# A change to a kernel

A Trainium2 kernel in raw Bass. Each change is traced through the code before it is run; then its result is given, and at the end why.

## The inputs

From the reference program:

~~~python
kernel_name = 'mk_recurrent_d2_jaxref_r8_56ee85'
~~~

The reference program's inputs, by name, type and shape:

~~~text
L0_attn_x: float32 [4, 1024, 128]
L0_attn_Wq: float32 [128, 128]
L0_attn_Wk: float32 [128, 128]
L0_attn_Wv: float32 [128, 128]
L0_attn_Wproj: float32 [128, 128]
L0_attn_lq1: float32 [8]
L0_attn_lk1: float32 [8]
L0_attn_lq2: float32 [8]
L0_attn_lk2: float32 [8]
L0_ffn_w_gate: float32 [352, 128]
L0_ffn_w_up: float32 [352, 128]
L0_ffn_w_down: float32 [128, 352]
L1_attn_Wq: float32 [128, 128]
L1_attn_Wk: float32 [128, 128]
L1_attn_Wv: float32 [128, 128]
L1_attn_Wo: float32 [128, 128]
L1_attn_norm_const: float32 [1, 16, 1, 1]
L1_ffn_wg: float32 [8, 128]
L1_ffn_w1: float32 [8, 256, 128]
L1_ffn_w3: float32 [8, 256, 128]
L1_ffn_w2: float32 [8, 128, 256]
~~~

## The kernel

This version passes the check below. Parts that the changes do not touch are left out, as marked.

~~~python
import math
from contextlib import ExitStack, contextmanager
import numpy as np
import concourse.bass as bass
from concourse import mybir
F32 = mybir.dt.float32
F16 = mybir.dt.float16
U32 = mybir.dt.uint32
ALU = mybir.AluOpType
ACT = mybir.ActivationFunctionType
AX = mybir.AxisListType
ds = bass.ds
P = 128
BATCH, T, C = 4, 1024, 128
TILES = BATCH * T // P
GT = 4
GROUPS = TILES // GT
GN = GT * P
HEADS0 = 8
SUB = 2 * HEADS0
HD = 8
QUADS = 4
RB = P // QUADS
KB = T // P
QC = 512
NQC = T // QC
INNER = 352
BLK = 16
ICH = [(0, 128), (128, 128), (256, 96)]
HEADS1 = 16
EXPERTS, EI = 8, 256
SETS, SET = 2, BATCH // 2
SLOTS = (SET * 2 * T + EXPERTS * (P - 1)) // P
ROW = C + 1
BODY = 6
TRIO = BODY // 2
BODIES = SETS * SLOTS // BODY
SOON = 3
SPARE = BODY * P
ROUND_MAGIC = 1.5 * 2.0 ** 23
LAMBDA_INIT = 0.8 - 0.6 * math.exp(-0.3 * 4)
RMS_EPS = float(np.finfo(np.float32).eps)
LN_EPS = 1e-5
FP4_MAGIC = 2.0 ** 22
FP4_SHRINK = 1.0 - 2.0 ** -22
MAGNITUDE_BITS = 0x7FFFFFFF
class Memory:
    pass
def bcast(ap, axis, n):
    wide = ap.unsqueeze(axis)
    shape = list(wide.shape)
    shape[axis] = n
    return wide.broadcast_to(shape)
def once(eng, sem, count):
    if not (isinstance(count, int) and count <= 0):
        eng.wait_ge(sem, count)
@contextmanager
def phase(nc, label):
    sems = []
    with ExitStack() as ctx:
        def sb(name, cols, dt=F32):
            return ctx.enter_context(nc.sbuf_tensor(f"{label}_{name}", [P, cols], dt))[:, :]
        def bank(name, banks=1, dt=F32):
            return ctx.enter_context(nc.psum_tensor(f"{label}_{name}", [P, banks * (512 if dt == F32 else 1024)], dt))[:, :]
        def sem(name):
            sems.append(nc.alloc_semaphore(name=f"{label}_{name}"))
            return sems[-1]
        yield sb, bank, sem
        nc.clear_and_free_semaphores(sems)
        nc.all_engine_barrier()
def load_x(eng, io, m, b):
    src = io["L0_attn_x"].rearrange("b (t p) c -> b p t c", p=P)[b]
    return eng.dma_start(m.x[:, b * T:(b + 1) * T].rearrange("p (t c) -> p t c", c=C), src)
def setup_phase(nc, io, m):
    with phase(nc, "setup") as (sb, bank, sem), ExitStack() as ctx:
# ... lines 76 to 91 left out
        def _(act):
# ... lines 93 to 103 left out
            nc.scalar.activation(ndiv, nsig, ACT.Exp, scale=-math.log(T)).then_inc(act_small, 1)
            act.wait_ge(x_in, 16)
        @block.gpsimd
        def _(pool):
# ... lines 108 to 110 left out
            nc.gpsimd.affine_select(out=m.ident, in_=m.ident, compare_op=ALU.not_equal, fill=1.0, base=0,
                                    pattern=[[-1, P]], channel_multiplier=1).then_inc(ident_made, 1)
            heads = m.block_mask.rearrange("p (h d) -> p h d", d=HD)
            nc.gpsimd.affine_select(out=heads, in_=heads, compare_op=ALU.is_ge, fill=0.0, base=0,
                                    pattern=[[-HD, HEADS1], [0, HD]], channel_multiplier=1).then_inc(const_made, 1)
            pool.wait_ge(const_made, 3)
            nc.gpsimd.affine_select(out=heads, in_=heads, compare_op=ALU.is_ge, fill=0.0, base=HD - 1,
                                    pattern=[[HD, HEADS1], [0, HD]], channel_multiplier=-1).then_inc(const_made, 1)
# ... lines 119 to 155 left out
def project_phase(nc, io, m):
    with phase(nc, "project") as (sb, bank, sem), ExitStack() as ctx:
# ... lines 158 to 160 left out
        xn = [sb(f"xn{i}", GN) for i in range(2)]
# ... lines 162 to 177 left out
        x_in, fp4_in, late_in = [sem(f"x_in{b}") for b in range(1, BATCH)], sem("fp4_in"), sem("late_weights_in")
# ... lines 179 to 202 left out
        def run(eng, body, after=lambda u: None):
# ... lines 204 to 208 left out
            with eng.Fori(0, GROUPS // 2 - 2) as it:
# ... lines 210 to 216 left out
        def _(dve):
            def body(a, b, c, d):
# ... lines 219 to 222 left out
                if a:
                    g, odd = a
                    once(dve, normed, g)
                    if isinstance(g, int) and g == 2:
                        for seq in range(1, BATCH):
                            dve.wait_ge(x_in[seq - 1], 16)
                    for j in range(GT):
                        ins = nc.vector.bn_stats(stats[:, 6 * j:6 * j + 6], m.x[:, ds(g * GN + j * P, P)])
# ... lines 231 to 236 left out
                if c:
# ... lines 238 to 240 left out
                    once(dve, k_low, g)
# ... lines 242 to 248 left out
                if a:
# ... lines 250 to 253 left out
                    once(dve, xn_saved[odd], (g - odd) * 8)
                    once(dve, x_turned, g - 1)
                    for j in range(GT):
                        ins = nc.vector.tensor_scalar(xn[odd][:, j * P:(j + 1) * P], m.x[:, ds(g * GN + j * P, P)],
# ... lines 258 to 299 left out
        def _(sp):
# ... lines 301 to 305 left out
            for seq in range(1, BATCH):
# ... lines 307 to 309 left out
            with sp.Fori(0, GROUPS // 2) as it:
                for half in range(2):
                    sp.wait_ge(normed, 2 * it + half + 1)
                    sp.dma_start(m.xn[:, ds((2 * it + half) * GN, GN)], xn[half]).then_inc(xn_saved[half], 16)
# ... lines 314 to 327 left out
        def _(act):
            def keep(group, q):
                g, odd = group
                act.wait_ge(qk_turned[q], g + 1)
                dst = m.qk[:, ds((g - odd) * (QUADS * T) + q * 2 * T, 2 * T)].rearrange("p (w n) -> p w n", w=2)
                nc.scalar.activation(dst[:, :, odd * GN:(odd + 1) * GN], ps_turn[q % 2].rearrange("p (w n) -> p w n", w=2),
                                     ACT.Copy).then_inc(qk_kept[q], 1)
            def body(a, b, c, d):
# ... lines 336 to 340 left out
                if b:
                    g, odd = b
                    for h in range(2):
# ... lines 344 to 347 left out
                        dst = m.v[:, ds((g - odd) * (T // 2), T)].rearrange("p (q t d) -> p t q d", q=QUADS, d=RB)
# ... lines 349 to 379 left out
        def _(pe):
            def turn_quads(group, quads):
                g, odd = group
                for q in quads:
                    if q >= 2:
                        pe.wait_ge(qk_kept[q - 2], g + 1)
                    else:
                        once(pe, qk_kept[q + 2], g)
# ... lines 388 to 392 left out
            def body(a, b, c, d):
                if b:
                    g, odd = b
                    pe.wait_ge(xt_kept, g + 1)
                    for h in range(2):
                        once(pe, half_normed[h], g)
                        once(pe, v_kept[h], g)
# ... lines 400 to 408 left out
                if a:
                    g, odd = a
                    pe.wait_ge(normed, g + 1)
                    once(pe, xt_kept, g)
                    for j in range(GT):
                        ins = nc.tensor.transpose(ps_xt[:, j * P:(j + 1) * P], xn[odd][:, j * P:(j + 1) * P], m.ident)
# ... lines 415 to 417 left out
            def after(u):
# ... lines 419 to 422 left out
                for j in {0: (0, 1), GROUPS: (2, 3, 4)}.get(u, ()):
                    once(pe, w_kept, j)
# ... lines 425 to 438 left out
def fp4_part(nc, dve, part, src, buf, out, floor, steps, count):
# ... lines 440 to 452 left out
    if part == 2:
        dve.wait_ge(steps[3], count)
        nc.vector.tensor_scalar(power.bitcast(U32), out.bitcast(U32), MAGNITUDE_BITS, None, ALU.bitwise_and).then_inc(steps[4], 1)
# ... lines 456 to 463 left out
def attention_phase(nc, io, m):
    with phase(nc, "attend") as (sb, bank, sem), ExitStack() as ctx:
        ITER = BATCH * QUADS // 2
# ... lines 467 to 469 left out
        qk_slot = [sb(f"qk_slot{i}", 2 * T, F16) for i in range(2)]
# ... lines 471 to 483 left out
        zeros = sb("zeros", TRIO * ROW)
# ... lines 485 to 514 left out
        def run(eng, place):
# ... lines 516 to 521 left out
            with eng.Fori(1, ITER - 1) as it:
# ... lines 523 to 528 left out
        def _(sp):
            for slot in range(2):
                sp.dma_start(qk_slot[slot], m.qk[:, slot * 2 * T:(slot + 1) * 2 * T]).then_inc(qk_staged[slot], 16)
            nat = m.w13_in.rearrange("p (e w i h) -> p e w i h", e=EXPERTS, w=2, h=P)
# ... lines 533 to 536 left out
            sp.dma_start(m.wg_in[0:EXPERTS, :], io["L1_ffn_wg"]).then_inc(w_in, 16)
            sp.wait_ge(zero_made, 1)
            blank = m.slots.rearrange("(a p r) c -> a p (r c)", p=P, r=TRIO)
            for a in range(SETS * SLOTS // TRIO):
                sp.dma_start(blank[a], zeros).then_inc(slots_blank, 16)
            with sp.Fori(0, ITER - 1) as it:
                for slot in range(2):
                    sp.wait_ge(s_made[NS - 1], 2 * it + slot + 1)
                    sp.dma_start(qk_slot[slot], m.qk[:, ds((2 * it + slot + 2) * 2 * T, 2 * T)]).then_inc(qk_staged[slot], 16)
            for slot in range(2):
                sp.wait_ge(qk_staged[slot], 16 * ITER)
            sp.wait_ge(slots_blank, 16 * SETS * SLOTS // TRIO)
            sp.wait_ge(w_in, 16 * 5)
        @block.gpsimd
        def _(pool):
            def stage_v(w, slot):
                src = m.v[:, ds(w * KB * RB, KB * RB)].rearrange("p (j h d) -> p j h d", h=2, d=2 * HD)
# ... lines 554 to 559 left out
            def square_heads(it):
                once(pool, head_var_made, it)
                pool.wait_ge(head_centred, it + 1)
                ao = m.ao[:, ds(it * AO, AO)]
                nc.gpsimd.tensor_tensor(head_sq, ao, ao, ALU.mult).then_inc(head_squared, 1)
            def quad(w, slot, last=False, heads_of=None):
                for n, (qc, _, _, edge) in enumerate(BLOCKS):
                    if n == LAST[0] + 2 and heads_of is not None:
                        square_heads(heads_of)
                    if n == LAST[0] + 1 and not last:
                        once(pool, pv_made[NB - 1], w)
# ... lines 571 to 578 left out
            nc.gpsimd.affine_select(out=causal, in_=causal, compare_op=ALU.is_ge, fill=0.0, base=0,
                                    pattern=[[1, P]], channel_multiplier=-1).then_inc(v_blank, 1)
# ... lines 581 to 586 left out
            with pool.Fori(1, ITER - 1) as it:
# ... lines 588 to 593 left out
        def _(act):
            def place(it, n):
                if n < STEPS:
# ... lines 597 to 601 left out
                    else:
                        once(act, pv_made[(NS + k - PROBS) // 2], w)
# ... lines 604 to 614 left out
        def _(dve):
            def keep_o(w, qc):
                dve.wait_ge(pv_made[LAST[qc]], w + 1)
                once(dve, o_turned[qc], w)
                nc.vector.tensor_copy(o_t[qc], ps_o).then_inc(o_kept[qc], 1)
            def join_o(w, qc):
# ... lines 621 to 630 left out
                dst = m.ao[:, ds(w * KB * RB + qc * QT * RB, QT * RB)].rearrange("p (q d) -> p q d", d=2 * HD)
                nc.vector.tensor_tensor(dst, pair[:, :, 0], pair[:, :, 1], ALU.add).then_inc(o_joined[qc], 1)
            def round_x(it, part):
                ins = fp4_part(nc, dve, part, m.xn[:, ds(it * GN, GN)], x_buf, xq, 1e-12, xq_step, it + 1)
                if part == 3:
                    ins.then_inc(xq_made, 1)
            def place(it, n):
# ... lines 638 to 643 left out
                ao = m.ao[:, ds(it * AO, AO)].rearrange("p (n d) -> p n d", d=2 * HD)
# ... lines 645 to 651 left out
                if n == LATE:
                    dve.wait_ge(head_squared, it + 1)
                    nc.vector.tensor_reduce(m.head_var[:, ds(it * NH, NH)], head_sq.rearrange("p (n d) -> p n d", d=2 * HD),
# ... lines 655 to 682 left out
                if (i := tile_at(n, 24)) is not None:
                    dve.wait_ge(ty_made, 4 * it + i + 1)
                    nc.vector.scalar_tensor_tensor(out=m.g0[:, ds(it * GN + i * P, P)], in0=ty, scalar=1.0, in1=ps_x[:, 0:P],
# ... lines 686 to 690 left out
        def _(pe):
            def scores(w, it, slot, k):
# ... lines 693 to 697 left out
                else:
                    once(pe, exp_made[NS + k - 2], w)
                for s in range(2):
                    rows = slice(RB * (2 * (k % 2) + s), RB * (2 * (k % 2) + s + 1))
                    ins = nc.tensor.matmul(ps_s[k % 2][:, s * QC:(s + 1) * QC - off], qk_slot[slot][rows, T + j * P:T + (j + 1) * P],
                                           qk_slot[slot][rows, qc * QC + off:(qc + 1) * QC], start=True, stop=True)
                ins.then_inc(s_made[k], 1)
            def values(w, it, slot, n):
# ... lines 706 to 708 left out
                if j == 0:
                    if qc >= 1:
                        pe.wait_ge(o_kept[qc - 1], w + 1)
                    else:
                        once(pe, o_kept[NQC - 1], w)
# ... lines 714 to 722 left out
            def place(it, n):
# ... lines 724 to 736 left out
                if (i := tile_at(n, 4)) is not None:
                    if i == 0:
                        pe.wait_ge(xq_made, it + 1)
                    once(pe, u_made, 4 * it + i)
# ... lines 741 to 745 left out
                if (i := tile_at(n, 8)) is not None:
                    once(pe, h_made, 4 * it + i)
                    nc.tensor.matmul(ps_up[:, 0:INNER], xq_t[i % 2], m.gu_w[:, INNER:2 * INNER], start=True,
                                     stop=True).then_inc(up_made, 1)
                if (i := tile_at(n, 19)) is not None:
# ... lines 751 to 753 left out
                    else:
                        once(pe, o_joined[1], 2 * it)
# ... lines 756 to 766 left out
def load_tiles(sp, m, b, i):
    src = m.slots.rearrange("(n j p) c -> n p j c", j=TRIO, p=P)[ds(2 * b + i, 1)]
    return sp.dma_start(m.x_pairs[i].rearrange("p (j c) -> p j c", c=ROW), src.rearrange("a p j c -> (a p) j c"))
def scatter_rows(pool, m, rows, scattered):
    for t, c in rows:
        g, j = divmod(t, SET * T // P)
        pool.indirect_dma_start(m.slots, bass.IndirectOffsetOnAxis(m.slot_index[g][c][:, j:j + 1], 0),
                                m.rows[c][:, t * ROW:(t + 1) * ROW], None).then_inc(scattered, 16)
def linear_phase(nc, io, m):
    with phase(nc, "linear") as (sb, bank, sem), ExitStack() as ctx:
        TB = T // P
# ... lines 778 to 781 left out
        hdev, hrstd = sb("head_dev", BATCH * NH), sb("head_rstd", NH)
        y, y_t = sb("head_normed", T), sb("head_turned", T)
        prod = sb("gated", T)
        stats, moments, sdev, rstd, pad = (sb(n, c) for n, c in (
            ("stats", TB * 6), ("moments", TB * 2), ("sdev", TB), ("rstd", TB), ("pad", 1)))
        xt = sb("xn1_turned", T)
        qk_sq = sb("qk_square", HT * 2 * C)
        qk = sb("qk1", TB * 2 * C)
        v, q_t = sb("v1", T), sb("q1_turned", T)
        nsum, nroot, nrec = (sb(n, HT * 2 * HEADS1) for n in ("norm_sum", "norm_root", "norm_rec"))
        kv, kvo = sb("kv_masked", P), sb("kv_out", P)
        LG, SG, TS = TB * EXPERTS, SET * TB * EXPERTS, SET * TB
        order, logit, rest = (sb(n, LG) for n in ("expert_order", "logits", "logits_rest"))
        hot1, hot2, place = (sb(n, SG) for n in ("first_hot", "second_hot", "place"))
        hot = sb("hot", SG + EXPERTS, F16)
        top1, top2, code = sb("top1", TB), sb("top2", TB), sb("code", TB)
        before, earlier = sb("tokens_before", P), sb("experts_before", EXPERTS * EXPERTS)
        before16, ones16 = sb("tokens_before16", P, F16), sb("ones16", P, F16)
        tile_no, tile_nof = sb("tile_number_int", SLOTS * EXPERTS, U32), sb("tile_number", SLOTS * EXPERTS)
        tile_sel, tile_exp = sb("tile_select", SLOTS * EXPERTS), sb("tile_expert", SETS * SLOTS)
        count, n_tiles, lead, first, end = (sb(n, c) for n, c in (
            ("count", EXPERTS), ("expert_tiles", EXPERTS), ("lead", EXPERTS * EXPERTS), ("first_tile", EXPERTS),
            ("end_tile", EXPERTS)))
        digit, word, carry = sb("digit", SETS * SLOTS), sb("body_word", BODIES), sb("carried_word", BODIES)
        after = sb("next_expert", BODIES, U32)
        slot1, slot2 = sb("slot1", TS), sb("slot2", TS)
        w2_in = sb("w2_in", EXPERTS * EI)
# ... lines 809 to 830 left out
        grid = lambda x: x.rearrange("p (t e) -> p t e", e=EXPERTS)
# ... lines 832 to 834 left out
        batch = lambda x, u: x[:, u * T:(u + 1) * T]
# ... lines 836 to 838 left out
        w13 = m.w13.rearrange("p (e c) -> p e c", c=2 * EI)
        w2 = m.w2.rearrange("p (e c) -> p e c", c=EI)
        turns = []
        for e in range(EXPERTS):
            turns.append(([m.w13_in[:, (4 * e + i) * P:(4 * e + i + 1) * P] for i in range(4)], w13[:, e]))
        for e in range(0, EXPERTS, 2):
            turns.append(([w2_in[:, (2 * e + i) * P:(2 * e + i + 1) * P] for i in range(4)],
                          m.w2[:, e * EI:(e + 2) * EI]))
        def run(eng, turn):
            for u in range(BATCH):
                turn(u, heads=u + 2 < BATCH, tokens=u + 1 < BATCH, result=u >= 1)
        def bank_pair(part):
            return c4[:, (part % 2) * HT:(part % 2 + 1) * HT]
        turns.append(([m.wg_in[0:EXPERTS, :]], m.wg))
        block = ctx.enter_context(nc.Block())
        @block.sync
        def _(sp):
            sp.dma_start(w2_in.rearrange("p (e i) -> p e i", i=EI),
                         io["L1_ffn_w2"].rearrange("e h i -> h e i")).then_inc(w2_loaded, 16)
            rows = [m.rows[c].rearrange("p (t c) -> p t c", c=ROW) for c in range(2)]
            for u in range(BATCH):
                for h in range(2):
                    sp.wait_ge(normed[h], u + 1)
                once(sp, row_copied, 16 * u)
                sp.dma_start(rows[1][:, u * TB:(u + 1) * TB, 0:C],
                             rows[0][:, u * TB:(u + 1) * TB, 0:C]).then_inc(row_copied, 16)
            sp.wait_ge(row_copied, 16 * BATCH)
# ... lines 866 to 871 left out
        def _(dve):
            def head_norm(u):
                dve.wait_ge(hdev_made, 1)
                once(dve, head_normed, u)
                nc.vector.reciprocal(hrstd, hdev[:, u * NH:(u + 1) * NH]).then_inc(hrstd_made, 1)
                dve.wait_ge(hrstd_made, u + 1)
                once(dve, y_turned, u)
# ... lines 879 to 887 left out
            def stat(u):
                dve.wait_ge(x1_made, u + 1)
                for j in range(TB):
                    ins = nc.vector.bn_stats(stats[:, 6 * j:6 * j + 6], m.x[:, u * T + j * P:u * T + (j + 1) * P])
# ... lines 892 to 897 left out
            def norm(u):
# ... lines 899 to 901 left out
                for h in range(2):
                    for j in half(h):
                        ins = nc.vector.tensor_scalar(token(u * TB + j), m.x[:, u * T + j * P:u * T + (j + 1) * P],
# ... lines 905 to 909 left out
            def first_choice(u):
# ... lines 911 to 913 left out
                then(nc.vector.tensor_tensor(grid(of_set(hot1, u)), grid(logit), bcast(top1, 2, EXPERTS), ALU.is_equal), u, 2)
                then(nc.vector.tensor_tensor(of_set(hot1, u), of_set(hot1, u), order, ALU.mult), u, 3)
                then(nc.vector.tensor_reduce(code, grid(of_set(hot1, u)), AX.X, ALU.max), u, 4)
                then(nc.vector.tensor_tensor(grid(of_set(hot1, u)), grid(order), bcast(code, 2, EXPERTS), ALU.is_equal), u, 5)
            def second_logits(u):
# ... lines 919 to 921 left out
                then(nc.vector.tensor_tensor(grid(of_set(hot2, u)), grid(rest), bcast(top2, 2, EXPERTS), ALU.is_equal), u, 8)
            def second_choice(u):
                then(nc.vector.tensor_tensor(of_set(hot2, u), of_set(hot2, u), order, ALU.mult), u, 9)
                then(nc.vector.tensor_reduce(code, grid(of_set(hot2, u)), AX.X, ALU.max), u, 10)
                then(nc.vector.tensor_tensor(grid(of_set(hot2, u)), grid(order), bcast(code, 2, EXPERTS), ALU.is_equal), u, 11)
# ... lines 927 to 930 left out
            def norm_qk(u, part):
# ... lines 932 to 936 left out
                if part == 0:
                    once(dve, q_turned, u)
# ... lines 939 to 946 left out
            def place_pairs(g):
                dve.wait_ge(rank_made, g + 1)
                then(nc.vector.tensor_scalar(n_tiles, ps_b[:, 512 + SG:512 + SG + EXPERTS], P / 2 - 0.5, 1.0 / P, ALU.add, ALU.mult), g, 12)
                then(nc.vector.tensor_scalar(n_tiles, n_tiles, ROUND_MAGIC, ROUND_MAGIC, ALU.add, ALU.subtract), g, 13)
                by8 = lambda x: x.rearrange("p (a b) -> p a b", b=EXPERTS)
                then(nc.vector.tensor_tensor(by8(lead), by8(earlier), bcast(n_tiles, 1, EXPERTS), ALU.mult), g, 14)
# ... lines 953 to 957 left out
                nc.vector.tensor_tensor(by8(tile_sel), by8(tile_nof), bcast(end, 1, SLOTS), ALU.is_ge)
                then(nc.vector.tensor_tensor(hot2, hot2, place, ALU.mult), g, 17)
                nc.vector.tensor_reduce(slot1, grid(hot1), AX.X, ALU.add)
                nc.vector.tensor_reduce(tile_exp[:, g * SLOTS:(g + 1) * SLOTS], by8(tile_sel), AX.X, ALU.add)
                then(nc.vector.tensor_reduce(slot2, grid(hot2), AX.X, ALU.add), g, 18)
                for c, slot in enumerate((slot1, slot2)):
                    ins = nc.vector.tensor_scalar(m.slot_index[g][c], slot, float(g * SLOTS * P), None, ALU.add)
                ins.then_inc(index_made, 1)
            def spell_bodies():
                nc.vector.scalar_tensor_tensor(out=tile_exp, in0=tile_exp, scalar=EXPERTS - 1.0, in1=digit, op0=ALU.min,
                                               op1=ALU.mult).then_inc(words_made, 1)
                dve.wait_ge(words_made, 1)
                by_body = tile_exp.rearrange("p (b s) -> p b s", s=BODY)
                nc.vector.tensor_reduce(word, by_body, AX.X, ALU.add)
                nc.vector.tensor_tensor(carry, by_body[:, :, BODY - 2], by_body[:, :, BODY - 1], ALU.add).then_inc(words_made, 1)
                dve.wait_ge(words_made, 2)
                nc.vector.tensor_scalar(word, word, float(EXPERTS ** 2), None, ALU.mult).then_inc(words_made, 1)
                dve.wait_ge(words_made, 3)
                nc.vector.scalar_tensor_tensor(out=word[:, 1:BODIES], in0=carry[:, 0:BODIES - 1], scalar=float(EXPERTS) ** (2 - BODY),
                                               in1=word[:, 1:BODIES], op0=ALU.mult, op1=ALU.add).then_inc(words_made, 1)
                dve.wait_ge(words_made, 4)
                nc.vector.tensor_copy(m.body_experts, word)
                nc.vector.tensor_copy(after[:, 0:BODIES - 1], by_body[:, 1:BODIES, 0]).then_inc(words_made, 1)
                dve.wait_ge(words_made, 5)
                nc.vector.tensor_scalar(after, after, 3 * (BODY + 2), None, ALU.logical_shift_left).then_inc(words_made, 1)
                dve.wait_ge(words_made, 6)
                nc.vector.tensor_tensor(m.body_experts, m.body_experts, after, ALU.bitwise_or)
            for e in range(EXPERTS):
                nc.vector.memset(grid(order)[:, :, e], float(EXPERTS - e))
            for i in range(BODY):
                nc.vector.memset(digit.rearrange("p (b s) -> p b s", s=BODY)[:, :, i], float(EXPERTS ** i))
            nc.vector.memset(hot[:, SG:SG + EXPERTS], 0.0)
# ... lines 990 to 1025 left out
        def _(pool):
            def add_x(u):
                pool.wait_ge(gated, u + 1)
                nc.gpsimd.tensor_tensor(batch(m.x, u), batch(m.x, u), prod, ALU.add).then_inc(x1_made, 1)
            def scatter(n, end):
                pool.wait_ge(row_copied, 16 * SET)
                pool.wait_ge(index_made, 1)
                pool.sem_inc(scatter_go, 1)
                scatter_rows(pool, m, [(t, c) for t in range(TS) for c in range(2)][n:end], scattered)
            for c in range(2):
                nc.gpsimd.iota(m.rows[c].bitcast(U32).rearrange("p (t c) -> p t c", c=ROW)[:, :, C], pattern=[[2 * P, TILES]],
                               base=SPARE + c * P, channel_multiplier=1).then_inc(row_marked, 1)
            nc.gpsimd.memset(before, 1.0).then_inc(const_made, 1)
            nc.gpsimd.memset(earlier, 1.0).then_inc(const_made, 1)
            nc.gpsimd.iota(tile_no.rearrange("p (j e) -> p j e", e=EXPERTS), pattern=[[1, SLOTS], [0, EXPERTS]], base=0,
                           channel_multiplier=0)
            pool.wait_ge(const_made, 3)
            nc.gpsimd.affine_select(out=before, in_=before, compare_op=ALU.is_ge, fill=0.0, base=-1,
                                    pattern=[[1, P]], channel_multiplier=-1).then_inc(const_made, 1)
            grid8 = earlier.rearrange("p (a b) -> p a b", b=EXPERTS)
            nc.gpsimd.affine_select(out=grid8, in_=grid8, compare_op=ALU.is_ge, fill=0.0, base=-1,
                                    pattern=[[1, EXPERTS], [-1, EXPERTS]], channel_multiplier=0).then_inc(const_made, 1)
            def turn(u, heads=True, tokens=True, result=True):
                if tokens:
                    add_x(u + 1)
# ... lines 1051 to 1054 left out
            add_x(0)
            pool.wait_ge(row_marked, 2)
            run(pool, turn)
            pool.wait_ge(row_copied, 16 * BATCH)
            pool.wait_ge(index_made, SETS)
            pool.sem_inc(scatter_go, 1)
# ... lines 1061 to 1064 left out
        def _(act):
# ... lines 1066 to 1072 left out
            def keep_x(u, h):
                cols = slice(h * T // 2, (h + 1) * T // 2)
                act.wait_ge(x_turned[h], u + 1)
                nc.scalar.activation(xt[:, cols], ps_f[:, cols], ACT.Copy).then_inc(xt_kept[h], 1)
            def square_qk(u, part):
# ... lines 1078 to 1080 left out
                else:
                    once(act, nsum_made[PARTS - 1], u)
# ... lines 1083 to 1098 left out
            def keep_weights(first, last):
                for j in range(first, last):
# ... lines 1101 to 1132 left out
            keep_s(BATCH - 1)
        @block.tensor
        def _(pe):
            def turn_y(u):
                pe.wait_ge(head_normed, u + 1)
                once(pe, route[0], u)
# ... lines 1139 to 1153 left out
            def route_logits(u):
                for h in range(2):
                    pe.wait_ge(xt_kept[h], u + 1)
                    for j in half(h):
                        ins = nc.tensor.matmul(ps_f[:, j * EXPERTS:(j + 1) * EXPERTS], xt[:, j * P:(j + 1) * P], m.wg,
                                               start=True, stop=True)
                ins.then_inc(logits_made, 1)
            def project_qkv(u, part):
                if part >= 2:
                    pe.wait_ge(qk_normed[part - 2], u + 1)
                else:
                    once(pe, qk_normed[PARTS + part - 2], u)
# ... lines 1166 to 1170 left out
            def count_ranks(g):
                pe.wait_ge(hot_made, SET * (g + 1))
                pe.wait_ge(s_kept, SET * (g + 1) - 1)
                rank = ps_b[:, 512:512 + SG + EXPERTS]
                nc.tensor.matmul(rank, before16, hot, start=True, stop=False)
                for j in range(1, TS + 1):
                    ins = nc.tensor.matmul(rank[:, j * EXPERTS:SG + EXPERTS], ones16, hot[:, 0:SG + EXPERTS - j * EXPERTS],
                                           start=False, stop=j == TS)
                ins.then_inc(rank_made, 1)
            def multiply_kv(u, part):
                pe.wait_ge(qk_normed[part], u + 1)
                pe.wait_ge(v_kept[part], u + 1)
                if part == 0:
                    once(pe, s_kept, u)
# ... lines 1185 to 1205 left out
            def turn_weights(first, last):
                for j in range(first, last):
# ... lines 1208 to 1216 left out
            pe.wait_ge(w2_loaded, 16)
            turn_weights(4, len(turns))
            turn_x(0)
            pe.wait_ge(w_kept, len(turns))
            route_logits(0), project_qkv(0, 0), turn_y(1)
            def turn(u, heads=True, tokens=True, result=True):
                if tokens:
                    project(u + 1)
                project_qkv(u, 1)
                if result:
                    attend(u - 1)
                project_qkv(u, 2)
                if u % SET == SET - 1:
                    count_ranks(u // SET)
                project_qkv(u, 3)
                for part in range(PARTS - 1):
                    multiply_kv(u, part)
                if tokens:
                    turn_x(u + 1)
                    route_logits(u + 1)
                multiply_kv(u, PARTS - 1)
                if tokens:
                    project_qkv(u + 1, 0)
                multiply_kvo(u)
                if heads:
                    turn_y(u + 2)
                turn_q(u)
            run(pe, turn)
            attend(BATCH - 1)
def expert_phase(nc, io, out, m):
    with phase(nc, "expert") as (sb, bank, sem), ExitStack() as ctx:
# ... lines 1248 to 1263 stand in the diff
        ps_x, ps_a = ([bank(f"{n}{i}") for i in range(2)] for n in ("ps_x", "ps_a"))
        ps_y = bank("ps_y")
        weigh, rows_scattered, spare_made = sem("weigh"), sem("rows_scattered"), sem("spare_made")
        x_loaded = [sem(f"x_loaded{i}") for i in range(2)]
# ... lines 1268 to 1274 stand in the diff
        send_go = sem("send_go")
        y_v = m.outputs[SPARE:SPARE + 2 * BATCH * T].rearrange("(n p) c -> p n c", p=P)
        out_v = out.rearrange("b (t p) c -> p (b t) c", p=P)
# ... lines 1278 to 1284 stand in the diff
            return x[:, ds(first_tile(k, n), TT)]
        def run(eng, pairs, rest):
            pairs(0, first=True)
            with eng.Fori(1, READY) as b:
                pairs(b)
            with eng.Fori(READY, READY + HANDS) as b:
                pairs(b, tok=b - READY)
            for b in range(READY + HANDS, BODIES):
                pairs(b, last=b == BODIES - 1)
            rest(BODIES - 1)
        last_hands = [(k, HANDS if k == 0 else 0) for k in range(HANDS)]
        block = ctx.enter_context(nc.Block())
        @block.sync
        def _(sp):
            def load_next(b, wait_rows=False):
                for i in range(2):
                    sp.wait_ge(x_turned[TRIO * i + TRIO - 1], b + 1)
                    sp.wait_ge(goal_kept[i], b + 1)
                    if wait_rows and i == SLOTS // TRIO % 2:
                        sp.wait_ge(rows_scattered, 16 * 2 * (SET * T // P - SOON))
                    load_tiles(sp, m, b + 1, i).then_inc(x_loaded[i], 16)
            def load_y(k, n):
                once(sp, summed[k], n)
                sp.dma_start(by_tile(y_in[k]), y_v[:, ds(2 * first_tile(k, n), 2 * TT)]).then_inc(y_loaded[k], 16)
            def store(k, n):
                sp.wait_ge(res_made[k], n + 1)
                sp.dma_start(out_v[:, ds(first_tile(k, n), TT)], by_tile(res[k])).then_inc(stored[k], 16)
            SECOND = SLOTS // SB
            load_next(0)
            with sp.Fori(1, SECOND - 1) as b:
                load_next(b)
# ... lines 1316 to 1323 stand in the diff
            with sp.Fori(READY + 1, READY + HANDS - 1) as b:
                load_next(b)
                load_y(0, b - READY + 1)
                store(0, b - READY - 1)
            for b in range(READY + HANDS - 1, BODIES - 1):
                load_next(b)
# ... lines 1330 to 1337 stand in the diff
                store(k, n)
            for i in range(2):
                sp.wait_ge(x_loaded[i], 16 * (BODIES - 1))
            for k, n in last_hands:
                sp.wait_ge(y_loaded[k], 16 * n + 16)
                sp.wait_ge(stored[k], 16 * n + 16)
        @block.gpsimd
# ... lines 1345 to 1359 stand in the diff
                nc.gpsimd.tensor_tensor(choice(k, 0), choice(k, 0), bcast(tiles_of(w_1, k, n), 2, C), ALU.mult).then_inc(weighed1[k], 1)
            def add_x(k, n):
                pool.wait_ge(scaled[k], n + 1)
                nc.gpsimd.tensor_tensor(res[k], res[k], m.x[:, ds(first_tile(k, n) * P, TT * P)], ALU.add).then_inc(res_made[k], 1)
            nc.gpsimd.iota(spare, pattern=[[P, BODY]], base=0, channel_multiplier=1).then_inc(spare_made, 1)
            later = [(t, c) for t in range(SET * T // P + SOON, TILES) for c in range(2)]
            for b in range(EARLY):
                for i in range(2):
# ... lines 1368 to 1384 stand in the diff
                add_x(k, n)
        @block.vector
        def _(dve):
            def activate(b, s):
                c = s % 3
                dve.wait_ge(th_made[s], b + 1)
                nc.vector.scalar_tensor_tensor(out=silu[c], in0=th[c], scalar=1.0, in1=ps_h[c][:, 0:EI], op0=ALU.add,
                                               op1=ALU.mult).then_inc(silu_made[s], 1)
                dve.wait_ge(silu_made[s], b + 1)
                nc.vector.tensor_tensor(act_e[c], silu[c], ps_h[c][:, EI:2 * EI], ALU.mult).then_inc(a_made[s], 1)
            def keep_goal(b, i):
                once(dve, x_loaded[i], 16 * b)
                nc.vector.tensor_tensor(goal[:, ds(BODY * b + TRIO * i, TRIO)],
                                        x_in[i].bitcast(U32).rearrange("p (j c) -> p j c", c=ROW)[:, :, C],
# ... lines 1399 to 1407 stand in the diff
            def weighted_sum(k, n):
                dve.wait_ge(weighed1[k], n + 1)
                dve.wait_ge(weighed2[k], n + 1)
                nc.vector.tensor_tensor(by_tile(y_sum[k]), choice(k, 0), choice(k, 1), ALU.add).then_inc(summed[k], 1)
            def finish(k, n):
                dve.wait_ge(ty_made[k], n + 1)
                nc.vector.scalar_tensor_tensor(out=y_sum[k], in0=ty[k], scalar=1.0, in1=y_sum[k], op0=ALU.add,
                                               op1=ALU.mult).then_inc(gated[k], 1)
                dve.wait_ge(gated[k], n + 1)
                once(dve, stored[k], 16 * n)
                nc.vector.scalar_tensor_tensor(out=res[k], in0=y_sum[k], scalar=0.25, in1=m.s1[:, ds(first_tile(k, n) * P, TT * P)],
                                               op0=ALU.mult, op1=ALU.mult).then_inc(scaled[k], 1)
            def pairs(b, first=False, last=False, tok=None):
                for s in range(SB):
                    if s % TRIO == 0:
                        keep_goal(b, s // TRIO)
                    activate(b, s)
                    if s >= 2:
                        keep_y(b, s - 2)
                    elif not first:
                        keep_y(b - 1, SB + s - 2)
                    if tok is not None:
                        if s == 1:
                            weigh_second(0, tok)
                        if s == 3:
                            weighted_sum(0, tok)
                        if s == 5:
                            finish(0, tok)
            def rest(b):
                for s in (SB - 2, SB - 1):
                    keep_y(b, s)
# ... lines 1439 to 1450 left out
            dve.wait_ge(spare_made, 1)
            run(dve, pairs, rest)
        @block.scalar
        def _(act):
# ... lines 1455 to 1457 left out
            def keep_a(b, s):
                act.wait_ge(a_turned[s], b + 1)
                nc.scalar.activation(act_t[s % 2], ps_a[s % 2][:, 0:EI], ACT.Copy).then_inc(at_kept[s], 1)
# ... lines 1461 to 1463 left out
            def pairs(b, first=False, last=False, tok=None):
                for s in range(SB):
                    act.wait_ge(h_made[s], b + 1)
                    nc.scalar.activation(th[s % 3], ps_h[s % 3][:, 0:EI], ACT.Tanh, scale=0.5).then_inc(th_made[s], 1)
                    if s + 2 < SB:
                        keep_x(b, s + 2)
                    elif not last:
                        keep_x(b + 1, s + 2 - SB)
                    if s >= 1:
                        keep_a(b, s - 1)
                    elif not first:
                        keep_a(b - 1, SB - 1)
                    if tok is not None and s == 4:
                        gate(0, tok)
# ... lines 1478 to 1484 left out
            def rest(b):
                keep_a(b, SB - 1)
# ... lines 1487 to 1494 left out
            run(act, pairs, rest)
        @block.tensor
        def _(pe):
            def turn_x(b, s):
                if s % TRIO == 0:
                    once(pe, x_loaded[s // TRIO], 16 * b)
                if s >= 2:
                    pe.wait_ge(xt_kept[s - 2], b + 1)
                else:
                    once(pe, xt_kept[SB + s - 2], b)
                nc.tensor.transpose(ps_x[s % 2][:, 0:P], x_tile(s), m.ident).then_inc(x_turned[s], 1)
            def up(b, s, expert):
# ... lines 1507 to 1509 left out
                else:
                    once(pe, a_made[SB + s - 3], b)
                nc.tensor.matmul(ps_h[s % 3], x_t[s % 3], m.w13[:, ds(expert * (2 * EI), 2 * EI)], start=True,
                                 stop=True).then_inc(h_made[s], 1)
            def turn_a(b, s):
# ... lines 1515 to 1517 left out
                else:
                    once(pe, at_kept[SB + s - 2], b)
# ... lines 1520 to 1522 left out
            def down(b, s, expert):
                pe.wait_ge(at_kept[s], b + 1)
                if s >= 1:
                    pe.wait_ge(y_kept[s - 1], b + 1)
                else:
                    once(pe, y_kept[SB - 1], b)
                for c in range(2):
                    ins = nc.tensor.matmul(ps_y[:, 0:P], act_t[s % 2][:, c * P:(c + 1) * P],
                                           m.w2[:, ds(expert * EI + c * P, P)], start=c == 0, stop=c == 1)
                ins.then_inc(y_made[s], 1)
            def experts(b):
                word = pe.value_load(m.body_experts[0:1, ds(b, 1)], min_val=0, max_val=EXPERTS ** (SB + 3) - 1)
                known = {}
                def expert(i):
                    if i not in known:
                        known[i] = (word >> (3 * i)) & (EXPERTS - 1)
                    return known[i]
                return expert
            def pairs(b, first=False, last=False, tok=None):
                expert = experts(b)
                for s in range(SB):
                    if s >= 1:
                        up(b, s, expert(s + 2))
                    if s + 2 < SB:
                        turn_x(b, s + 2)
                    elif not last:
                        turn_x(b + 1, s + 2 - SB)
                    if s >= 1:
                        turn_a(b, s - 1)
                    elif not first:
                        turn_a(b - 1, SB - 1)
                    if s >= 2:
                        down(b, s - 2, expert(s))
                    elif not first:
                        down(b - 1, SB + s - 2, expert(s))
                if not last:
                    up(b + 1, 0, expert(SB + 2))
            def rest(b):
                expert = experts(b)
                turn_a(b, SB - 1)
                for s in (SB - 2, SB - 1):
                    down(b, s, expert(s + 2))
            for s in range(2):
                turn_x(0, s)
            up(0, 0, experts(0)(2))
            run(pe, pairs, rest)
def build(nc, io, out):
    with ExitStack() as ctx:
        def sb(name, cols, dt=F32, ctx=ctx):
            return ctx.enter_context(nc.sbuf_tensor(name, [P, cols], dt))[:, :]
# ... lines 1573 to 1584 stand in the diff
            m.lam = sb("lam", QC // P * QUADS, F32, layer0)
            m.qk = sb("qk_parts", BATCH * QUADS * 2 * T, F16, layer0)
            with ExitStack() as natural:
                m.att_nat, m.fp4_nat = sb("att_nat", 8 * P, F32, natural), sb("fp4_nat", 6 * P + INNER, F32, natural)
                setup_phase(nc, io, m)
                project_phase(nc, io, m)
            m.ao, m.g0 = m.v, m.xn
            attention_phase(nc, io, m)
        m.w13, m.w2, m.wg = sb("w13", EXPERTS * 2 * EI), sb("w2", EXPERTS * EI), sb("wg", EXPERTS)
        m.s1, m.gap = sb("attn1_out", BATCH * T), sb("logit_gap", TILES)
        m.rows = [sb(f"rows{c}", TILES * ROW) for c in range(2)]
        m.slot_index = [[sb(f"slot_index{g}_{c}", SET * T // P, U32) for c in range(2)] for g in range(SETS)]
        m.x_pairs = [sb(f"x_pairs{i}", TRIO * ROW) for i in range(2)]
        m.body_experts = sb("body_experts", BODIES, U32)
        linear_phase(nc, io, m)
        expert_phase(nc, io, out, m)
_INS = ["L0_attn_x", "L0_attn_Wq", "L0_attn_Wk", "L0_attn_Wv", "L0_attn_Wproj", "L0_attn_lq1", "L0_attn_lk1",
        "L0_attn_lq2", "L0_attn_lk2", "L0_ffn_w_gate", "L0_ffn_w_up", "L0_ffn_w_down", "L1_attn_Wq", "L1_attn_Wk",
        "L1_attn_Wv", "L1_attn_Wo", "L1_attn_norm_const", "L1_ffn_wg", "L1_ffn_w1", "L1_ffn_w3", "L1_ffn_w2"]
def rope_table():
    freq = 1.0 / 10000.0 ** (np.arange(0, HD, 2, dtype=np.float32) / HD)
    angle = np.outer(np.arange(T, dtype=np.float32), freq)
    return np.concatenate([np.cos(angle), np.sin(angle)], axis=1).astype(np.float32)
def kernel(**inputs):
    import concourse.bacc as bacc
    from concourse.bass_utils import run_bass_kernel_spmd
    nc = bacc.Bacc("TRN2", target_bir_lowering=False, num_devices=1)
    arrays, io = {}, {}
    for name in _INS:
        arrays[name] = np.ascontiguousarray(inputs[name])
    arrays["rope"] = rope_table()
    for name, a in arrays.items():
        io[name] = nc.dram_tensor(name, a.shape, F32, kind="ExternalInput").ap()
    out = nc.dram_tensor("out", (BATCH, T, C), F32, kind="ExternalOutput").ap()
    build(nc, io, out)
    return run_bass_kernel_spmd(nc, [arrays], core_ids=[0]).results[0]["out"]
~~~

## The check

Each version is built for the chip and then run in the instruction-level simulator with its race detector on. The run must end, and the outputs must be finite and agree with the reference within bounds. A version can fail by a data race, a semaphore race, a deadlock, NaN or inf, wrong values, a read of memory that it has not written, or a refusal by the build. The simulator fills memory that was never written with NaN and refuses most reads of bytes that still belong to an earlier tile. The race detector takes semaphore waits and drains, with what follows from them, as order. Queue order serves between TensorE's matmuls and transposes, except in the row-tile case below; on another engine it does not order a compute instruction's write after an earlier compute instruction's read, whatever the distance. It also counts as data races, when nothing orders them, two engines on one PSUM bank and 32-partition quadrant, reads included; two matmuls from different row tiles of one tiling mode into one bank and quadrant; and two Pool instructions in which different Q7 cores both read or both write the same 16 partitions, the cores being counted from each operand's start partition. A wait on an engine's compute instruction covers its earlier compute instructions. Most reads of SBUF or PSUM bytes last written under another tensor's name are refused, padding included.

## Change 1, to the kernel above

~~~diff
--- before.py
+++ after.py
@@ -1248,16 +1248,14 @@
         SB = BODY
         TT = 4
         HANDS = SET * T // P // TT
-        READY = -(-SLOTS // SB) + 1
+        READY = -(-SLOTS // SB) + 2
         EARLY = 5
         gap_exp, w_1, w_2 = sb("gap_exp", TILES), sb("weight1", TILES), sb("weight2", TILES)
         x_in = m.x_pairs
         x_t = [sb(f"x_t{i}", P) for i in range(3)]
         th, silu = [sb(f"tanh{i}", EI) for i in range(3)], [sb(f"silu{i}", EI) for i in range(3)]
         act_e, act_t = [sb(f"hidden{i}", EI) for i in range(3)], [sb(f"hidden_t{i}", EI) for i in range(2)]
-        y_out = [sb(f"y_out{i}", TRIO * P) for i in range(2)]
         goal, spare = sb("goal", SETS * SLOTS, U32), sb("spare_row", BODY, U32)
-        goal_now = [sb(f"goal_now{i}", TRIO, U32) for i in range(2)]
         y_in = [sb(f"y_in{k}", 2 * TT * P) for k in range(HANDS)]
         y_sum, ty, res = ([sb(f"{n}{k}", TT * P) for k in range(HANDS)] for n in ("y_sum", "y_tanh", "result"))
         ps_h = [bank(f"ps_h{i}") for i in range(3)]
@@ -1268,7 +1266,8 @@
         x_turned, xt_kept, h_made, th_made, silu_made, a_made, a_turned, at_kept, y_made, y_kept = (
             [sem(f"{n}{i}") for i in range(SB)] for n in (
                 "x_turned", "xt_kept", "h_made", "th_made", "silu_made", "a_made", "a_turned", "at_kept", "y_made", "y_kept"))
-        goal_kept, goal_set, y_sent = ([sem(f"{n}{i}") for i in range(2)] for n in ("goal_kept", "goal_set", "y_sent"))
+        goal_kept = [sem(f"goal_kept{i}") for i in range(2)]
+        y_sent = [sem(f"y_sent{g}") for g in range(SETS)]
         y_loaded, weighed1, weighed2, summed, ty_made, gated, scaled, res_made, stored = (
             [sem(f"{n}{k}") for k in range(HANDS)] for n in (
                 "y_loaded", "weighed1_", "weighed2_", "summed", "ty_made", "gated", "scaled", "res_made", "stored"))
@@ -1278,7 +1277,6 @@
         by_tile = lambda x: x.rearrange("p (t c) -> p t c", c=C)
         x_tile = lambda s: x_in[s // TRIO][:, s % TRIO * ROW:s % TRIO * ROW + C]
         choice = lambda k, w: y_in[k].rearrange("p (t w c) -> p t w c", w=2, c=C)[:, :, w]
-        FIRST_SENT = (-(-SLOTS // TRIO) + 1) // 2, -(-SLOTS // TRIO) // 2
         def first_tile(k, n):
             return TT * n if k == 0 else TT * (HANDS + k)
         def tiles_of(x, k, n):
@@ -1316,8 +1314,7 @@
             load_next(SECOND - 1, wait_rows=True)
             for b in range(SECOND, READY):
                 load_next(b)
-            for i in range(2):
-                sp.wait_ge(y_sent[i], 16 * TRIO * FIRST_SENT[i])
+            sp.wait_ge(y_sent[0], 16 * SLOTS)
             load_y(0, 0)
             load_next(READY)
             load_y(0, 1)
@@ -1330,8 +1327,7 @@
                 store(0, b - READY - 1)
             for n in range(BODIES - 2 - READY, HANDS):
                 store(0, n)
-            for i in range(2):
-                sp.wait_ge(y_sent[i], 16 * TRIO * BODIES)
+            sp.wait_ge(y_sent[1], 16 * SLOTS)
             for k, n in last_hands:
                 load_y(k, n)
             for k, n in last_hands:
@@ -1345,15 +1341,12 @@
         def _(pool):
             def send(b, i):
                 pool.wait_ge(goal_kept[i], b + 1)
-                once(pool, y_sent[i], 16 * TRIO * b)
-                pool.sem_inc(send_go, 1)
-                nc.gpsimd.tensor_copy(goal_now[i], goal[:, ds(BODY * b + TRIO * i, TRIO)]).then_inc(goal_set[i], 1)
-                pool.wait_ge(goal_set[i], b + 1)
                 for j in range(TRIO):
+                    t = BODY * b + TRIO * i + j
                     pool.wait_ge(y_kept[TRIO * i + j], b + 1)
                     pool.sem_inc(send_go, 1)
-                    pool.indirect_dma_start(m.outputs, bass.IndirectOffsetOnAxis(goal_now[i][:, j:j + 1], 0),
-                                            y_out[i][:, j * P:(j + 1) * P], None).then_inc(y_sent[i], 16)
+                    pool.indirect_dma_start(m.outputs, bass.IndirectOffsetOnAxis(goal[:, t:t + 1], 0),
+                                            m.y_out[:, t * P:(t + 1) * P], None).then_inc(y_sent[t // SLOTS], 16)
             def weigh_first(k, n):
                 pool.wait_ge(weigh, 4)
                 pool.wait_ge(y_loaded[k], 16 * n + 16)
@@ -1368,17 +1361,14 @@
                     n = 2 * b + i
                     scatter_rows(pool, m, later[n * len(later) // (2 * EARLY):(n + 1) * len(later) // (2 * EARLY)], rows_scattered)
                     send(b, i)
-            with pool.Fori(EARLY, READY) as b:
+            for b in range(EARLY, BODIES):
+                hand = 0 <= b - READY < HANDS
+                if hand:
+                    weigh_first(0, b - READY)
                 for i in range(2):
                     send(b, i)
-            with pool.Fori(READY, READY + HANDS) as b:
-                weigh_first(0, b - READY)
-                for i in range(2):
-                    send(b, i)
-                add_x(0, b - READY)
-            for b in range(READY + HANDS, BODIES):
-                for i in range(2):
-                    send(b, i)
+                if hand:
+                    add_x(0, b - READY)
             for k, n in last_hands:
                 weigh_first(k, n)
             for k, n in last_hands:
@@ -1399,9 +1389,7 @@
                                         spare[:, TRIO * i:TRIO * (i + 1)], ALU.max).then_inc(goal_kept[i], 1)
             def keep_y(b, s):
                 dve.wait_ge(y_made[s], b + 1)
-                if s % TRIO == 0:
-                    once(dve, y_sent[s // TRIO], 16 * TRIO * b)
-                nc.vector.tensor_copy(y_out[s // TRIO][:, s % TRIO * P:(s % TRIO + 1) * P], ps_y[:, 0:P]).then_inc(y_kept[s], 1)
+                nc.vector.tensor_copy(m.y_out[:, ds((BODY * b + s) * P, P)], ps_y[:, 0:P]).then_inc(y_kept[s], 1)
             def weigh_second(k, n):
                 dve.wait_ge(y_loaded[k], 16 * n + 16)
                 nc.vector.tensor_tensor(choice(k, 1), choice(k, 1), bcast(tiles_of(w_2, k, n), 2, C), ALU.mult).then_inc(weighed2[k], 1)
@@ -1573,12 +1561,14 @@
         m = Memory()
         m.slots = nc.dram_tensor("slots", (SETS * SLOTS * P, ROW), F32, kind="Internal").ap()
         m.outputs = nc.dram_tensor("expert_outputs", (SPARE + 2 * BATCH * T, C), F32, kind="Internal").ap()
-        m.x, m.xn, m.v = (sb(n, BATCH * T) for n in ("x", "xn_all", "v_all"))
+        m.x, shared = sb("x", BATCH * T), sb("xn_v_w13", 3 * BATCH * T)
+        m.xn, m.v, m.w13_in = (shared[:, i * BATCH * T:(i + 1) * BATCH * T] for i in range(3))
+        m.y_out = shared[:, 0:SETS * SLOTS * P]
         m.att_w = sb("att_w", 8 * P)
         m.head_var = sb("head_var", BATCH * KB * HEADS0)
         m.ident, m.block_mask = sb("ident", P), sb("block_mask", P)
         m.eps_ln, m.eps_rms, m.eps_head = sb("eps_ln", 1), sb("eps_rms", 1), sb("eps_head", 1)
-        m.w13_in, m.wg_in = sb("w13_in", EXPERTS * 2 * EI), sb("router_in", P)
+        m.wg_in = sb("router_in", P)
         with ExitStack() as layer0:
             m.gu_w, m.down_w = sb("gate_up_w", 2 * INNER, F32, layer0), sb("down_w", 3 * P, F32, layer0)
             m.rope, m.ident16 = sb("rope_table", KB * HD, F32, layer0), sb("ident16", P, F16, layer0)
~~~

### Trace

1. The hunks, in order.
 - `READY` goes from `-(-SLOTS // SB) + 1` to `+ 2`. The `y_out` and `goal_now` buffers leave the phase.
 - `goal_set` goes. `y_sent` becomes one semaphore per set instead of one per half body.
 - `FIRST_SENT` goes.
 - SP waits `y_sent[0] >= 16 * SLOTS` before `load_y(0, 0)`, and `y_sent[1] >= 16 * SLOTS` before the last hands.
 - Pool `send` loses its `y_sent` wait and the copy to `goal_now`. It reads offsets from `goal[:, t:t+1]` and data from `m.y_out[:, t*P:(t+1)*P]`.
 - Pool's loops after `EARLY` become one Python loop to `BODIES`.
 - DVE `keep_y` loses its `y_sent` wait and writes `m.y_out`.
 - In `build`, `m.xn`, `m.v` and `m.w13_in` become slices of one tensor `shared`, and `m.y_out` overlays its first `SETS * SLOTS * P` columns.

2. Constants. `SLOTS` = (2·2·1024 + 8·127)//128 = 5112//128 = 39. `SETS * SLOTS` = 78 and `BODIES` = 78//6 = 13. `HANDS` = 2048//128//4 = 4. ceil(39/6) = 7, so `READY` was 8 and is now 9. `READY + HANDS` was 12 and is now 13, which equals `BODIES`.

3. Space and shapes. The three old tensors of 4096 columns become one of 12288 columns: `EXPERTS * 2 * EI` = 4096 = `BATCH * T`. `m.y_out` takes 78·128 = 9984 columns, inside 12288. The phase loses 768 + 6 columns. Space shrinks, so this closes.

4. Does `m.y_out` overwrite live data? It covers `m.xn`, `m.v` and 1792 columns of `m.w13_in`. The printed readers of these are in the earlier phases: `turns` in the linear phase transposes `m.w13_in`, while `m.ao` and `m.g0` are `m.v` and `m.xn`. The first write to `m.y_out` is `keep_y` in the expert phase, and each phase ends with `nc.all_engine_barrier()`. All slices carry one tensor's name, and each `m.y_out` tile is written by `keep_y` before `send` reads it, through `pool.wait_ge(y_kept[TRIO * i + j], b + 1)`. The overlay holds.

5. Are the removed `goal_now` waits needed? `goal` column t is written by `keep_goal`, which increments `goal_kept[i]`, and `send` waits `goal_kept[i] >= b + 1`. Column t is written once only, so no later write can pass the DMA's read. In Pool's new loop `b` is a Python int, so `t // SLOTS` is static. For b = 6, i = 0, t = 36, 37, 38 go to set 0; for i = 1, t = 39 starts set 1. Each `y_sent` collects exactly 39 increments of 16 = 624, and both SP waits ask for the full total, so a partial count cannot satisfy them. Closed.

6. Does the removal of `once(pool, y_sent[i], 16 * TRIO * b)` expose writes to DRAM? `keep_goal` takes the maximum of the row mark and `spare`, whose pattern repeats in every body: position s, partition p gives row 128·s + p. Blank slots in different bodies at one position therefore target one spare row. Before, body b's sends of half i waited for all earlier sends of that half. Now neither `goal_kept` nor `y_kept` follows from any completed send. The Trainium skill's page on DMA says two DMAs on one engine or queue are not ordered, and only the completion semaphore orders them. The spare rows look unused by any reader (`y_v` starts at row `SPARE`), but the overlapping writes are unordered. This is a possible data race, subject to which bodies hold blanks and to how the detector resolves indirect rows.

7. SP's trips with `READY` = 9. `load_next` runs for 0, then 1 to 4, then 5 (`SECOND` = 6), then 6 to 8, then 9, then 10 and 11 in `sp.Fori(READY + 1, READY + HANDS - 1)`. The Python range(12, 12) is empty. That is 12 loads per half, so `x_loaded[i]` ends at 192, matching SP's own wait `16 * (BODIES - 1)`. Stores: the loop does `store(0, 0)` and `store(0, 1)`, then range(2, 4) does 2 and 3. SP agrees with 13 bodies.

8. Pool's trips: `weigh_first(0, b - READY)` at b = 9 to 12, `add_x` after the sends. `y_loaded[0]` is raised by SP's `load_y(0, 0)` once set 0 is sent, which needs only sends up to b = 6. No cycle there.

9. The shared `run`, used by DVE, ACT and PE, is not altered. With `READY` = 9: `pairs(0, first=True)`, `Fori(1, 9)`, then `Fori(9, 13)` with `tok`, covering b = 9 to 12. Then `for b in range(READY + HANDS, BODIES)` is range(13, 13), which is empty. Before, it was range(12, 13), and it issued the only `pairs` call with `last=True`. Does any body now pass `last=True`? No: body 12 runs inside the `Fori` body, where `last` is False.

10. PE in body 12. At s = 4, `s + 2 < SB` is 6 < 6, false, and `elif not last` is taken: `turn_x(b + 1, 0)` with b + 1 = 13. Its first line, since 0 % 3 == 0, is `once(pe, x_loaded[0], 16 * b)` = 208. Could the register form skip the wait? `once` skips only for an int count at or below 0, so the wait is emitted. A middle trip checks the scheme: body 9 turns body 10, asking 160, given by `load_next(9)`, the tenth load. For body 13, `load_next(12)` would be needed, and SP stops at 11. `x_loaded[0]` stays at 192.

11. Consequences. PE stops at that wait, before `turn_a(12, 3)`, `down(12, 2)` and `rest(12)`. So `y_made[2]` never reaches 13, DVE waits in `keep_y(12, 2)`, Pool waits for `y_kept[2]`, and `y_sent[1]` never reaches 624. SP is left at that wait. ACT, whose `keep_x(13, 0)` stands before `keep_a(12, 3)` and needs PE's `turn_x(13, 0)`, also stops. The stop does not depend on the schedule.

12. Weighing. The unordered writes to the spare rows are possible and depend on the inputs and on how the detector treats scattered rows. The PE wait for 208 on a semaphore that can reach only 192 is met on every schedule. The forecast is a hang in body 12, with a DRAM write race as the second possibility.

Verdict before the run: it deadlocks (chance of passing: 3 in 100).

### Result

The version failed with a data race.

~~~text
RaceCondition: Single-core race (core 0)
WRITE(expert_outputs) without proper synchronization with prior op WRITE(expert_outputs) that updates expert_y_sent0 to 144, but this WRITE only waited on expert_y_sent0 >= 0 since its last clear or decrement (36 increments before that are not counted). Both are SDMA packets (numbered per (queue, engine) ring, over the whole run, in the order their producers registered them): prior is packet #53 on SWDGE queue 0 (qPoolDynamic) engine 3; current is packet #76 on SWDGE queue 0 (qPoolDynamic) engine 3: same ring (engine 3), but no packet from #53 up to (not including) #76 carries DMB or WB, and a [cut]
Prior Instruction I-5433 :  PL DMACopy out=[dt.float32@expert_outputs_set:[[128, 8960], [1, 128]]] in=[dt.float32@xn_v_w13_set+1024:[[12288, 128], [1, 128]], dt.uint32@expert_goal_set+8:[[78, 128], [1, 1]], R[Pool_last_index_5431]] queue=qPoolDynamic mode=Copy oob_is_err=True cce_op=AluOpType.bypass single_packet=False ant_dge_precooked=False  update:S[expert_y_sent0]+=16
Current Instruction I-5530 :  PL DMACopy out=[dt.float32@expert_outputs_set:[[128, 8960], [1, 128]]] in=[dt.float32@xn_v_w13_set+2560:[[12288, 128], [1, 128]], dt.uint32@expert_goal_set+20:[[78, 128], [1, 1]], R[Pool_last_index_5528]] queue=qPoolDynamic mode=Copy oob_is_err=True cce_op=AluOpType.bypass single_packet=False ant_dge_precooked=False  update:S[expert_y_sent0]+=16
~~~

## Trying a fix

Step 6 found it. The prior's +1024 and goal+8 are tile 8, body 1; the current's +2560 and goal+20 are tile 20, body 3. Both are at position 2, so their padding shares spare rows. Each tile needs its own. Steps 9 and 10 need `last=True` restored.

~~~diff
--- before.py
+++ after.py
@@ -37,5 +37,5 @@
 BODIES = SETS * SLOTS // BODY
 SOON = 3
-SPARE = BODY * P
+SPARE = SETS * SLOTS * P
 ROUND_MAGIC = 1.5 * 2.0 ** 23
 LAMBDA_INIT = 0.8 - 0.6 * math.exp(-0.3 * 4)
@@ -1256,5 +1256,5 @@
         th, silu = [sb(f"tanh{i}", EI) for i in range(3)], [sb(f"silu{i}", EI) for i in range(3)]
         act_e, act_t = [sb(f"hidden{i}", EI) for i in range(3)], [sb(f"hidden_t{i}", EI) for i in range(2)]
-        goal, spare = sb("goal", SETS * SLOTS, U32), sb("spare_row", BODY, U32)
+        goal, spare = sb("goal", SETS * SLOTS, U32), sb("spare_row", SETS * SLOTS, U32)
         y_in = [sb(f"y_in{k}", 2 * TT * P) for k in range(HANDS)]
         y_sum, ty, res = ([sb(f"{n}{k}", TT * P) for k in range(HANDS)] for n in ("y_sum", "y_tanh", "result"))
@@ -1286,8 +1286,9 @@
             with eng.Fori(1, READY) as b:
                 pairs(b)
-            with eng.Fori(READY, READY + HANDS) as b:
+            looped = min(READY + HANDS, BODIES - 1)
+            with eng.Fori(READY, looped) as b:
                 pairs(b, tok=b - READY)
-            for b in range(READY + HANDS, BODIES):
-                pairs(b, last=b == BODIES - 1)
+            for b in range(looped, BODIES):
+                pairs(b, last=b == BODIES - 1, tok=b - READY if b < READY + HANDS else None)
             rest(BODIES - 1)
         last_hands = [(k, HANDS if k == 0 else 0) for k in range(HANDS)]
@@ -1355,5 +1356,5 @@
                 pool.wait_ge(scaled[k], n + 1)
                 nc.gpsimd.tensor_tensor(res[k], res[k], m.x[:, ds(first_tile(k, n) * P, TT * P)], ALU.add).then_inc(res_made[k], 1)
-            nc.gpsimd.iota(spare, pattern=[[P, BODY]], base=0, channel_multiplier=1).then_inc(spare_made, 1)
+            nc.gpsimd.iota(spare, pattern=[[P, SETS * SLOTS]], base=0, channel_multiplier=1).then_inc(spare_made, 1)
             later = [(t, c) for t in range(SET * T // P + SOON, TILES) for c in range(2)]
             for b in range(EARLY):
@@ -1387,5 +1388,5 @@
                 nc.vector.tensor_tensor(goal[:, ds(BODY * b + TRIO * i, TRIO)],
                                         x_in[i].bitcast(U32).rearrange("p (j c) -> p j c", c=ROW)[:, :, C],
-                                        spare[:, TRIO * i:TRIO * (i + 1)], ALU.max).then_inc(goal_kept[i], 1)
+                                        spare[:, ds(BODY * b + TRIO * i, TRIO)], ALU.max).then_inc(goal_kept[i], 1)
             def keep_y(b, s):
                 dve.wait_ge(y_made[s], b + 1)
~~~

Spare rows 0 to 9983 now differ for every tile and partition, while real marks start at 9984, so `ALU.max` still picks them and no two sends share a row. Body 12 is peeled with `last=True` and `tok=3`, so PE never asks for 208. `spare` grows by 72 columns, under the 774 freed. The risk is left-out lines in `pairs` or `rest`; a pass is likely. Chance of passing: 85 in 100.

The patched version passed the check.

The run confirms the patch as a whole in the simulator; the patched version was not run on a chip. Neither half was run alone, so the peeled last body is not proven separately. It cures both faults without an added wait and gives up 9216 more rows of `m.outputs` in DRAM. "Each tile needs its own" is too strong: a wait for the earlier sends of the same half would also order them.

## Why change 1 failed

The deciding rule is in the message and in the Trainium skill's DMA page: one queue does not order two DMAs, the completion semaphore does. Before the change, `once(pool, y_sent[i], 16 * TRIO * b)` ordered each half's sends behind its earlier ones, and equal spare rows always share a half.

For the hang, a wait needs a producer: a count above the total of all increments is met on no schedule.

On a chip this race alone harms nothing in the printed code: `y_v` starts at `SPARE`, so no printed line reads the spare rows. Only the checker objects.

The trace in hindsight. Step 6 described this race correctly, but its "any completed send" is too wide: SP's wait on `y_sent[0]` stands before `load_y(0, 0)` and `load_next(READY)`, so Pool's sends from body 9 on do follow set 0's sends. Step 12 went wrong: it called the race "possible and depend on the inputs" and put the body 12 hang first. Counting would have settled it. Set 0 has 39·128 = 4992 slots for 4096 pairs, so 896 blanks share 768 spare rows and some rows must repeat, whatever the inputs. Those sends, t up to 38, end in body 6 at the latest, before body 12, so the race is met first.

The hang of steps 9 and 10 follows from the printed code, but no run showed it, since the race stopped the failing version.

Step 11 leaves SP at the `y_sent[1]` wait, which is false: `store(0, 3)` stands before it and waits `res_made[0] >= 4`, which `add_x(0, 3)` gives only after body 12's sends, so SP stops there.

To carry over. When a change removes a completion wait between scattered DMA writes, check whether their index sets can overlap, dummy rows included. Then place each fault found by the trip in which it is reached before ranking them.
